# A change to a kernel

A Trainium2 kernel in raw Bass. Each change is traced through the code before it is run; then its result is given, and at the end why.

## The inputs

From the reference program:

~~~python
kernel_name = 'mk_hybrid_d2_jaxref_r8_2926e0'
~~~

The reference program's inputs, by name, type and shape:

~~~text
L0_attn_a_x: float32 [1, 2048, 128]
L0_attn_a_w_qkv: float32 [384, 128]
L0_attn_a_w_out: float32 [128, 128]
L0_attn_a_q_norm_w: float32 [8]
L0_attn_a_k_norm_w: float32 [8]
L0_attn_b_W_qk: float32 [128, 256]
L0_attn_b_b_qk: float32 [256]
L0_attn_b_W_v: float32 [128, 256]
L0_attn_b_b_v: float32 [256]
L0_attn_b_W_g: float32 [128, 256]
L0_attn_b_b_g: float32 [256]
L0_attn_b_W_o: float32 [256, 128]
L0_attn_b_b_o: float32 [128]
L0_ffn_Win: float32 [128, 64]
L0_ffn_bin_: float32 [64]
L0_ffn_W1: float32 [64, 16]
L0_ffn_b1: float32 [64, 16]
L0_ffn_W2: float32 [64, 16]
L0_ffn_b2: float32 [64]
L0_ffn_Wout: float32 [64, 128]
L0_ffn_bout: float32 [128]
L1_attn_a_W_qkv: float32 [384, 128]
L1_attn_a_W_out: float32 [128, 128]
L1_attn_b_time_decay: float32 [128]
L1_attn_b_time_first: float32 [128]
L1_attn_b_time_mix_k: float32 [1, 1, 128]
L1_attn_b_time_mix_v: float32 [1, 1, 128]
L1_attn_b_time_mix_r: float32 [1, 1, 128]
L1_attn_b_Wk: float32 [128, 128]
L1_attn_b_Wv: float32 [128, 128]
L1_attn_b_Wr: float32 [128, 128]
L1_attn_b_Wo: float32 [128, 128]
L1_ffn_ln1_w: float32 [128]
L1_ffn_ln1_b: float32 [128]
L1_ffn_ln2_w: float32 [128]
L1_ffn_ln2_b: float32 [128]
L1_ffn_conv_w: float32 [128, 1, 3]
L1_ffn_attn_w: float32 [128, 384]
L1_ffn_proj_w: float32 [128, 128]
L1_ffn_router_w: float32 [128, 4]
L1_ffn_expert_wv: float32 [4, 128, 1024]
L1_ffn_expert_proj: float32 [4, 512, 128]
~~~

## The kernel

This version passes the check below. Parts that the changes do not touch are left out, as marked.

~~~python
import numpy as np
import concourse.bass as bass
from concourse import mybir
from contextlib import ExitStack
F32 = mybir.dt.float32
BF16 = mybir.dt.bfloat16
ACT = mybir.ActivationFunctionType
ALU = mybir.AluOpType
AX = mybir.AxisListType
T, C, H = 2048, 128, 16
P = 128
NT = T // P
D = C // H
BANK = 512
QC = BANK // P
NQ = T // BANK
# ... lines 17 to 19 left out
SHIFT = 2
VD = 16
HG = 4
# ... lines 23 to 27 left out
    def __init__(self, sem):
        self.sem, self.sent = sem, 0
    def at(self, n):
        return n + self.sent if self.sent else n
    def done(self, n):
        self.sent += n
class Kernel:
    def __init__(self, nc, ctx):
        self.nc, self.ctx, self.counters, self.count = nc, ctx, {}, 0
    def counter(self, name):
        if name not in self.counters:
            self.counters[name] = Counter(self.ctx.enter_context(self.nc.semaphore(name)))
        return self.counters[name]
    def sb(self, name, shape, dtype=F32, ctx=None):
        self.count += 1
        return (ctx or self.ctx).enter_context(self.nc.sbuf_tensor(f"{name}_{self.count}", shape, dtype))
    def ps(self, name, shape, ctx, dtype=F32):
        self.count += 1
        return ctx.enter_context(self.nc.psum_tensor(f"{name}_{self.count}", shape, dtype))
class Chain:
    def __init__(self, eng, counter):
        self.eng, self.counter, self.n = eng, counter, 0
    def __call__(self, ins):
        self.n += 1
        ins.then_inc(self.counter.sem, 1)
        self.eng.wait_ge(self.counter.sem, self.counter.at(self.n))
def bcast(ap, axis, n):
    a = ap.unsqueeze(axis)
    shape = list(a.shape)
    shape[axis] = n
    return a.broadcast_to(shape)
# ... lines 59 to 75 left out
    for sig in stored:
# ... lines 77 to 81 left out
        tp = k.ps("weight_t", [P, BANK], ctx)
        loaded, turned, kept = k.counter("loaded"), k.counter("weights_turned"), k.counter("weights_kept")
# ... lines 84 to 96 left out
            def _(sp):
                with nc.allow_non_contiguous_dma(reason="per-channel vectors"):
                    for dst, src in plain:
                        sp.dma_start(dst, src).then_inc(loaded.sem, 16)
                sp.wait_ge(loaded.sem, loaded.at(16 * len(plain)))
            @block.tensor
            def _(pe):
                pe.wait_ge(loaded.sem, loaded.at(16 * len(plain)))
                for b in range(QC):
                    ins = nc.tensor.transpose(tp[:, b * P:(b + 1) * P], w["raw"][:, b, :], w["ident"][:])
                ins.then_inc(turned.sem, 1)
            @block.scalar
            def _(act):
                act.wait_ge(turned.sem, turned.at(1))
                nc.scalar.copy(w["wT"][:, 0:QC, :].rearrange("p a b -> p (a b)"), tp[:]).then_inc(kept.sem, 1)
            @block.vector
            def _(dve):
                dve.wait_ge(loaded.sem, loaded.at(16 * len(plain)))
                nc.vector.memset(w["mask_row"][:, 0:BANK - P], 0.0).then_inc(kept.sem, 1)
                nc.vector.tensor_copy(w["mask_row"][:, BANK - P:BANK], maskf[:]).then_inc(kept.sem, 1)
                nc.vector.tensor_copy(w["ident16"][:], w["ident"][:]).then_inc(kept.sem, 1)
# ... lines 118 to 161 left out
        at = slice(half * M0, half * M0 + M0)
# ... lines 163 to 171 left out
class RowStats:
    def __init__(self, k, w, src):
        self.nc, self.src, self.raw, self.mv = k.nc, src, w["row_stats"], w["row_mv"]
        self.read, self.ready = k.counter("row_stats_read"), k.counter("row_stats_ready")
# ... lines 176 to 195 left out
    def done(self):
        self.read.done(NQ)
        self.ready.done(NQ)
def load_roots(k, w):
    k.nc.scalar.sqrt(w["root"][:], w["mask_row"][:, 0:1])
class Norm:
    def __init__(self, k, w, src, dst, dst_t, banks, ctx, affine=None, order=tuple(range(NQ)), known=True, twice=False, conv=None, eps=1e-5):
        self.k, self.nc, self.w, self.src, self.dst, self.dst_t = k, k.nc, w, src, dst, dst_t
        self.banks, self.affine, self.order, self.known, self.twice, self.conv, self.eps = banks, affine, order, known, twice, conv, eps
        self.raw, self.mv = w["row_stats"], w["row_mv"]
        self.N = 2 if twice else 1
        self.std, self.rstd, self.shift = (k.sb("ln_" + n, [P, self.N, NT], F32, ctx) for n in ("std", "rstd", "shift"))
        self.step, self.var_ready, self.std_ready, self.scale_ready = (k.counter("ln_" + n) for n in ("step", "var", "std", "scale"))
        self.dve_rows, self.act_rows, self.turned, self.kept = (k.counter("ln_" + n) for n in ("dve_rows", "act_rows", "turned", "kept"))
        self.conv_step, self.convolved, self.first_out = k.counter("conv_step"), k.counter("convolved"), k.counter("first_norm")
        self.conv_steps = 0
    def dve(self, dve, between=None, hook=None):
        nc, mv, std, rstd = self.nc, self.mv, self.std, self.rstd
        chain = Chain(dve, self.step)
# ... lines 215 to 221 left out
        ins = nc.vector.tensor_scalar(std[:, 0], mv[:, :, 1], self.eps, None, ALU.add)
# ... lines 223 to 237 left out
        self.steps = chain.n
# ... lines 239 to 262 left out
    def convolve(self, dve, q):
        nc, at, cw = self.nc, q * BANK, self.w["conv_w"]
        chain = Chain(dve, self.conv_step)
        chain.n = 2 * q
        here = self.conv[:, at:at + BANK]
        dve.wait_ge(self.kept.sem, self.kept.at(q + 1))
# ... lines 269 to 277 left out
    def turn(self, pe, n):
        q = self.order[n]
        pe.wait_ge(self.dve_rows.sem, self.dve_rows.at(n + 1))
        pe.wait_ge(self.act_rows.sem, self.act_rows.at(n + 1))
        for i in range(QC):
            ins = self.nc.tensor.transpose(self.banks[n][:, i * P:(i + 1) * P], self.dst[:, QC * q + i, :], self.w["ident"][:])
        ins.then_inc(self.turned.sem, 1)
    def wait(self, eng, n):
        sig = self.kept if self.conv is None else self.convolved
        eng.wait_ge(sig.sem, sig.at(n + 1))
    def wait_read(self, eng):
        for sig in (self.dve_rows, self.act_rows):
            eng.wait_ge(sig.sem, sig.at(NQ))
    def done(self):
        self.step.done(self.steps)
        for sig in (self.var_ready, self.std_ready, self.scale_ready):
            sig.done(1)
        for sig in (self.dve_rows, self.act_rows, self.turned, self.kept):
            sig.done(NQ)
        if self.conv is not None:
            self.conv_step.done(2 * NQ)
            self.convolved.done(NQ)
        if self.twice:
            self.first_out.done(NQ)
def transpose_stage(k, jobs, ident):
    nc = k.nc
    with ExitStack() as ctx:
        tp = k.ps("turn", [P, 4, BANK], ctx)
        turned, kept = k.counter("turned"), k.counter("turn_kept")
        units = [(src, dst, q) for src, dst in jobs for q in range(src.shape[1] // QC)]
        with nc.Block() as block:
            @block.tensor
            def _(pe):
                for n, (src, dst, q) in enumerate(units):
                    if n >= 4:
                        pe.wait_ge(kept.sem, kept.at(n - 3))
                    for i in range(QC):
                        ins = nc.tensor.transpose(tp[:, n % 4, i * P:(i + 1) * P], src[:, QC * q + i, :], ident[:])
                    ins.then_inc(turned.sem, 1)
            @block.scalar
            def _(act):
                for n, (src, dst, q) in enumerate(units):
                    act.wait_ge(turned.sem, turned.at(n + 1))
                    nc.scalar.copy(dst[:, q * BANK:(q + 1) * BANK], tp[:, n % 4, :]).then_inc(kept.sem, 1)
        turned.done(len(units))
        kept.done(len(units))
def output_stage(k, w, pairs, x, turns=(), norm=None):
    nc = k.nc
    with ExitStack() as ctx:
        src_t = [k.sb(f"turned{n}", [P, T], F32, ctx) for n in range(len(pairs))]
        tp = k.ps("turn", [P, 4, BANK], ctx)
        out = k.ps("project", [P, 4, BANK], ctx)
        turned, kept = k.counter("turned"), k.counter("turn_kept")
        ready, used = k.counter("projected"), k.counter("project_kept")
        stats = RowStats(k, w, x)
        NP = len(pairs)
        units = [(pairs[m][0][:, QC * q:QC * q + QC, :], src_t[m][:, q * BANK:(q + 1) * BANK]) for q in range(NQ) for m in range(NP)]
        units += turns
        with nc.Block() as block:
            @block.tensor
            def _(pe):
                def turn(n):
                    if n >= 4:
                        pe.wait_ge(kept.sem, kept.at(n - 3))
                    if norm and n % NP == 0:
                        pe.wait_ge(norm.scaled.sem, norm.scaled.at(n // NP + 1))
                    for i in range(QC):
                        ins = nc.tensor.transpose(tp[:, n % 4, i * P:(i + 1) * P], units[n][0][:, i, :], w["ident"][:])
                    ins.then_inc(turned.sem, 1)
                def project(q):
                    pe.wait_ge(kept.sem, kept.at((q + 1) * NP))
                    for i in range(QC * q, QC * q + QC):
                        s = i - QC * q
                        for m in range(NP):
                            ins = nc.tensor.matmul(out[:, q, s * C:(s + 1) * C], src_t[m][:, i * P:(i + 1) * P], pairs[m][1],
                                                   start=m == 0, stop=m == NP - 1)
                    ins.then_inc(ready.sem, 1)
                for q in range(NQ):
                    for n in range(q * NP, q * NP + NP):
                        turn(n)
                    if q > 0:
                        project(q - 1)
                for n in range(NQ * NP, len(units)):
                    turn(n)
                project(NQ - 1)
            @block.scalar
            def _(act):
                if norm:
                    norm.act(act)
                for n, (_, dst) in enumerate(units):
                    act.wait_ge(turned.sem, turned.at(n + 1))
                    nc.scalar.copy(dst, tp[:, n % 4, :]).then_inc(kept.sem, 1)
                load_roots(k, w)
            @block.vector
            def _(dve):
                if norm:
                    norm.dve(dve)
                for q in range(NQ):
                    dve.wait_ge(ready.sem, ready.at(q + 1))
                    tiles = x[:, QC * q:QC * q + QC, :]
                    nc.vector.tensor_tensor(tiles, out[:, q, :].rearrange("p (i c) -> p i c", c=C), tiles, ALU.add).then_inc(used.sem, 1)
                    stats.follow(dve, q, used)
        turned.done(len(units))
        kept.done(len(units))
        ready.done(NQ)
        used.done(NQ)
# ... lines 384 to 431 stand in the diff
    half = D // 2
    BANKS = 4
    units = [(job, i) for i in range(NT) for job in jobs]
    NU = len(jobs) * QC
    normed = mode == "norm"
    biased = jobs[0][2] is not None
    with ExitStack() as ctx:
        rest = k.sb("parts_rest", [P, 2, 2, BANK], F32, ctx)
        work = k.sb("rope_work", [P, QC, 2 * C], F32, ctx)
        out = [k.ps(f"project{n}", [P, BANK], ctx) for n in range(BANKS)]
        tp = [k.ps(f"turned_qk{n}", [P, 2, BANK], ctx) for n in range(2)]
        norm = Norm(k, w, banks=[tp[n // 2][:, n % 2, :] for n in range(NQ)], ctx=ctx, **norm)
        loaded = k.counter("rest_loaded")
        projected, evacuated = k.counter("qkv_projected"), k.counter("qkv_evacuated")
        ready, turned = k.counter("qk_ready"), k.counter("qk_turned")
        first_cut, rested, second_cut, last_cut = (k.counter("part_" + n) for n in ("first", "rest", "second", "last"))
        step = k.counter("qk_step")
        stored = parts_stored(k)
# ... lines 450 to 457 left out
        counts = []
        def tiles(c):
# ... lines 460 to 462 left out
        def load_rows(eng, c):
            eng.wait_ge(stored[c].sem, stored[c].at(NS))
            cols = slice(c * BANK, (c + 1) * BANK)
            load_k(eng, rows[1], parts_dram[1], 0, range(PARTS), cols, begun[c])
            load_q(eng, rows[0], parts_dram[0], 0, range(PARTS), cols, begun[c])
        with nc.Block() as block:
            @block.tensor
            def _(pe):
                def project(c):
                    norm.wait(pe, c)
                    for n in range(NU * c, NU * c + NU):
                        (chunks, _, _), i = units[n]
                        if n >= BANKS:
                            pe.wait_ge(evacuated.sem, evacuated.at(n + 1 - BANKS))
                        width = chunks[0][1].shape[-1]
                        for m, (x_t, wgt) in enumerate(chunks):
                            ins = nc.tensor.matmul(out[n % BANKS][:, 0:width], x_t[:, i * P:(i + 1) * P], wgt,
                                                   start=(m == 0), stop=(m == len(chunks) - 1))
                        ins.then_inc(projected.sem, 1)
                def turn(c):
                    pe.wait_ge(ready.sem, ready.at(c + 1))
                    if c == 1:
                        norm.wait(pe, NQ - 1)
                    if c >= 2:
                        pe.wait_ge(rested.sem, rested.at(c - 1))
                    for s in range(2):
                        for i in range(QC):
                            ins = nc.tensor.transpose(tp[c % 2][:, s, i * P:(i + 1) * P], qkv[:, QC * c + i, s * C:(s + 1) * C], w["ident"][:])
                    ins.then_inc(turned.sem, 1)
# ... lines 492 to 502 left out
            def _(act):
                def evacuate(c):
                    for u in range(NU * c, NU * c + NU):
                        (_, dst, _), i = units[u]
                        act.wait_ge(projected.sem, projected.at(u + 1))
                        nc.scalar.copy(dst[:, i, :], out[u % BANKS][:, 0:dst.shape[-1]]).then_inc(evacuated.sem, 1)
                def square(c):
# ... lines 510 to 512 left out
                    nc.scalar.activation(sq[:], qkv[:, tiles(c), 0:2 * C], ACT.Square).then_inc(squared.sem, 1)
# ... lines 514 to 525 left out
                for n in range(NQ):
                    act.wait_ge(turned.sem, turned.at(n + 1))
                    if n >= 2:
                        act.wait_ge(stored[n - 2].sem, stored[n - 2].at(NS))
                    nc.scalar.copy(turned_sb[:, n % 2, :, 0, :], tp[n % 2][:]).then_inc(first_cut.sem, 1)
# ... lines 531 to 537 left out
                    nc.scalar.copy(turned_sb[:, n % 2, :, 1, :], rest[:, n % 2]).then_inc(second_cut.sem, 1)
# ... lines 539 to 543 left out
            def _(dve):
                chain = Chain(dve, step)
                def rotate(c, last):
                    if c > 0:
                        dve.wait_ge(ready.sem, ready.at(c))
# ... lines 549 to 619 left out
            def _(pool):
                with nc.allow_non_contiguous_dma(reason="per-channel vectors"):
                    for dst, src in loads:
                        pool.dma_start(dst, src).then_inc(loaded.sem, 16)
            @block.sync
            def _(sp):
                if rows:
                    pad_rows(sp, w, *rows, padded)
                for c in range(NQ):
                    sp.wait_ge(last_cut.sem, last_cut.at(c + 1))
                    cols = slice(c * BANK, (c + 1) * BANK)
# ... lines 631 to 640 left out
        for sig in (ready, turned, first_cut, rested, second_cut, last_cut):
            sig.done(NQ)
        for sig in stored:
# ... lines 644 to 650 left out
UNITS = [(g, j if g % 2 == 0 else NQ - 1 - j) for g in range(NG) for j in range(NQ)]
LOAD_STEPS = 10
def attention_plan():
    steps = [(u, kt) for u, (_, j) in enumerate(UNITS) for kt in range(QC * (j + 1))]
# ... lines 655 to 657 left out
    for u, (_, j) in enumerate(UNITS):
# ... lines 659 to 668 left out
    ring, at = [], 0
# ... lines 670 to 695 left out
    counts = []
    with ExitStack() as ctx:
        uq, uk = ([first_rows[n], k.sb(f"group_{what}", [P, HG, T], BF16, ctx)] for n, what in enumerate("qk"))
        probs = k.sb("probs", [P, PSLOTS, 2, BANK], F32, ctx)
        v9 = k.sb("v_ones", [P, NT, H, D + 1], F32, ctx)
# ... lines 701 to 719 left out
        v_cleared, v_ready, acc_cleared = k.counter("v_cleared"), k.counter("v_ready"), k.counter("acc_cleared")
# ... lines 721 to 760 left out
            def _(pool):
                nc.gpsimd.memset(v9[:], 1.0).then_inc(v_cleared.sem, 1)
                for n, t in enumerate(DIAG):
                    for hp in range(2):
                        pool.wait_ge(expd.sem, expd.at(2 * t + hp + 1))
                        tile = probs[:, (2 * t + hp) % PSLOTS, :, 0:P]
                        nc.gpsimd.affine_select(tile, tile, [[0, 2], [1, P]], ALU.is_ge, 0.0, base=0, channel_multiplier=-1).then_inc(cut.sem, 1)
# ... lines 768 to 808 left out
                        last = nc.tensor.transpose(ring[n % RBANKS][:, i * P:(i + 1) * P], ot[:, i * P:(i + 1) * P], w["ident"][:])
# ... lines 810 to 930 left out
        for sig in begun:
            sig.done(NL)
        for sig in padded:
# ... lines 934 to 938 left out
        for sig in shift_in:
# ... lines 940 to 949 left out
        for sig in (v_cleared, v_ready, acc_cleared):
            sig.done(1)
def spline_ffn_stage(k, w, xn_t, x, norm):
    nc = k.nc
    HALF = T // 2
    with ExitStack() as ctx:
# ... lines 956 to 960 left out
        norm = Norm(k, w, banks=[out[:, q, :] for q in range(NQ)], ctx=ctx, order=(0, 2, 1, 3), **norm)
# ... lines 962 to 964 left out
        with nc.Block() as block:
# ... lines 966 to 986 left out
            def _(act):
                norm.act(act)
                for c in range(2):
                    act.wait_ge(fed.sem, fed.at(c + 1))
                    nc.scalar.activation(s2[:, c * BANK:(c + 1) * BANK], sp_in[:, c, :], ACT.Identity,
                                         bias=w["bin"][:, 0:1]).then_inc(s_ready.sem, 1)
                act.wait_ge(s_ready.sem, s_ready.at(2))
                for h in range(INNER):
                    if h >= 4:
                        act.wait_ge(summed.sem, summed.at(h - 3))
                    nc.scalar.activation(knot[:, h % 4, :], s2[:], ACT.Relu, bias=w["b1"][:, h:h + 1],
                                         scale=w["W1"][:, h:h + 1]).then_inc(knots.sem, 1)
                load_roots(k, w)
            @block.gpsimd
            def _(pool):
                norm.wait_read(pool)
                nc.gpsimd.tensor_tensor(x[:], x[:], bcast(w["bout"][:], 1, NT), ALU.add).then_inc(biased.sem, 1)
            @block.vector
            def _(dve):
# ... lines 1006 to 1016 left out
                for q in range(NQ):
                    dve.wait_ge(out_ready.sem, out_ready.at(q + 1))
                    part = x[:, QC * q:QC * q + QC, :]
# ... lines 1020 to 1030 left out
def chunk_stage(k, w, kk, v, q_t, k_t, width, keep, out, inner=True):
# ... lines 1032 to 1036 left out
    with ExitStack() as ctx:
# ... lines 1038 to 1056 left out
        with nc.Block() as block:
# ... lines 1058 to 1132 left out
            def _(dve):
                nc.vector.memset(state[:, 0, :], 0.0).then_inc(u_kept.sem, 1)
                def stage_k(i, slot, first=False):
                    if not first:
                        dve.wait_ge(o_ready.sem, o_ready.at(i - (SLOTS - 1)))
                    nc.vector.tensor_copy(ks[:, slot, :], kk[:, bass.ds(i, 1), :]).then_inc(staged_k.sem, 1)
# ... lines 1139 to 1141 left out
                def body(i, slot, first_two=False, early=False, last=False, ahead=True):
                    par = slot % 2
                    if inner:
                        for b in range(NB):
# ... lines 1146 to 1148 left out
                            nc.vector.tensor_tensor(sm[:, par, b, :].rearrange("p (j t) -> p j t", t=P), st_ps[b][:].rearrange("p (j t) -> p j t", t=P),
                                                    bcast(w["keep_kq"][:], 1, QC), ALU.mult).then_inc(masked.sem, 1)
                    if not last:
# ... lines 1152 to 1154 left out
                        nc.vector.tensor_tensor(state[:, (slot + 1) % SLOTS, :], u_ps[:, 0:VW], keep, ALU.mult).then_inc(u_kept.sem, 1)
# ... lines 1156 to 1165 left out
            def _(act):
# ... lines 1167 to 1171 left out
                def copy_pv(i, first=False):
# ... lines 1173 to 1175 left out
                    nc.scalar.copy(ot[:], pv_ps[:]).then_inc(pv_copied.sem, 1)
                def take_out(i, par):
                    act.wait_ge(o_ready.sem, o_ready.at(i + 1))
                    nc.scalar.copy(out[:, bass.ds(i, 1), :], o_ps[par][:, 0:VW]).then_inc(o_used.sem, 1)
# ... lines 1180 to 1182 left out
                def stage_v(i, slot):
                    nc.scalar.copy(vs[:, slot, :, 0:width], v[:, bass.ds(i, 1), :].rearrange("p o (h e) -> p (o h) e", e=width)).then_inc(staged_v.sem, 1)
# ... lines 1185 to 1197 left out
                    body(slot, slot)
                with act.Fori(1, NT // SLOTS - 1) as n:
                    for slot in range(SLOTS):
                        body(SLOTS * n + slot, slot)
                for slot in range(SLOTS):
                    body(NT - SLOTS + slot, slot, more=False)
        staged.done(NS * NT)
        if not inner:
            staged_k.done(NT)
            staged_v.done(NT)
        if inner:
            spread_act.done(NT)
            cleared.done(1)
            pv_ready.done(NT)
            pv_copied.done(NT)
            s_full.done(NB * NT)
            masked.done(NB * NT)
        o_ready.done(NT)
# ... lines 1216 to 1281 stand in the diff
    ACTU = [(i, 0, min(i * P, LONG)) for i in range(5, NT)]
    DVEU = []
    for i in range(1, NT):
        at = 0 if i < 5 else LONG
        while at < i * P:
            DVEU.append((i, at, min(BANK, i * P - at)))
            at += BANK
    ND = NT // QC
    NA, NV = len(ACTU), ND + len(DVEU)
    DRING = 3
    assert NV % DRING == 0
    OW = 32
    with ExitStack() as ctx:
        qm, km = (k.sb(f"head_{n}", [P, 2, T], BF16, ctx) for n in "qk")
        sm = k.sb("own_scores", [P, 2, T], F32, ctx)
        sa = k.sb("own_positive", [P, 2, T], F32, ctx)
        vh = k.sb("ret_v_head", [P, 2, NT, OW], F32, ctx)
        twice = k.sb("twice_sum", [P, OW], F32, ctx)
        ot = k.sb("own_out_turned", [P, BANK], F32, ctx)
        a_ps = [k.ps(f"abs_act_ps{n}", [P, LONG], ctx) for n in range(2)]
        d_ps = [k.ps(f"abs_dve_ps{n}", [P, BANK], ctx) for n in range(DRING)]
        o_ps = k.ps("own_out_ps", [P, BANK], ctx)
        loaded = [k.counter(f"ret_rows_loaded{n}") for n in range(2)]
        a_full, a_used, d_full, d_used = (k.counter("abs_" + n) for n in ("act_full", "act_used", "dve_full", "dve_used"))
        v_ready, abs_ready = k.counter("ret_v_ready"), k.counter("own_abs_ready")
# ... lines 1307 to 1321 left out
        with nc.Block() as block:
            @block.sync
            def _(sp):
                def body(h, par, first=False):
# ... lines 1326 to 1328 left out
                    for a in range(PARTS):
# ... lines 1330 to 1333 left out
                        sp.dma_start(qm[at, par, :], bcast(q_rows[h, a], 0, PARTS)).then_inc(loaded[par].sem, 16)
# ... lines 1335 to 1342 left out
            def _(pool):
# ... lines 1344 to 1346 left out
                nc.gpsimd.memset(part[:], 0.0).then_inc(cleared.sem, 1)
# ... lines 1348 to 1360 left out
                def body(h, par, first=False):
# ... lines 1362 to 1364 left out
                    nc.gpsimd.tensor_copy(vh[:, par, :, 0:VD], v[:, :, bass.ds(h * VD, VD)]).then_inc(v_ready.sem, 1)
# ... lines 1366 to 1369 left out
                nc.gpsimd.tensor_tensor(x[:], x[:], bcast(w["b_o"][:], 1, NT), ALU.add).then_inc(biased.sem, 1)
# ... lines 1371 to 1377 left out
            def _(pe):
                def own_out(h, par, piece, first=False):
                    if piece == 0:
                        pe.wait_ge(v_ready.sem, v_ready.at(h + 1))
# ... lines 1382 to 1394 left out
                        ins = nc.tensor.transpose(o_ps[:, j * P:(j + 1) * P], ot[:, j * P:(j + 1) * P], w["ident"][:])
                    ins.then_inc(o_turned.sem, 1)
                def body(h, turn, par, first=False, second=False):
                    pe.wait_ge(loaded[par].sem, loaded[par].at(turn * NL + NL))
                    for kind, n in order:
                        if kind == "a":
# ... lines 1401 to 1403 left out
                            i, at, width = ACTU[n]
# ... lines 1405 to 1417 left out
                        else:
                            i, at, width = DVEU[n - ND]
# ... lines 1420 to 1436 left out
            def _(act):
# ... lines 1438 to 1443 left out
                def body(h, par, first=False):
                    for n, (i, at, width) in enumerate(ACTU):
# ... lines 1446 to 1448 left out
                        ps = a_ps[(par * NA + n) % 2][:, 0:width]
# ... lines 1450 to 1457 left out
            def _(dve):
# ... lines 1459 to 1467 left out
                def body(h, par, first=False, first_two=False):
                    for n in range(NV):
# ... lines 1470 to 1476 left out
                        else:
                            i, at, width = DVEU[n - ND]
# ... lines 1479 to 1506 left out
class HeadNorm:
    def __init__(self, k, w, part, diag, ret, gate, ctx):
        self.k, self.part, self.diag, self.ret, self.gate = k, part, diag, ret, gate
        self.den = k.sb("ret_den", [P, NT, H], F32, ctx)
        self.sq = k.sb("ret_sq", [P, NT, H * VD], F32, ctx)
        self.ms = k.sb("ret_ms", [P, NT, H], F32, ctx)
        self.step, self.squared, self.ms_ready, self.std_ready, self.scaled = (
            k.counter("ret_" + n) for n in ("step", "squared", "ms", "std", "scaled"))
    def act(self, act):
        nc, ms = self.k.nc, self.ms
        nc.scalar.activation(self.sq[:], self.ret[:], ACT.Square).then_inc(self.squared.sem, 1)
        act.wait_ge(self.ms_ready.sem, self.ms_ready.at(1))
        nc.scalar.sqrt(ms[:], ms[:]).then_inc(self.std_ready.sem, 1)
    def dve(self, dve):
        nc, den, ms, sq = self.k.nc, self.den, self.ms, self.sq
        chain = Chain(dve, self.step)
# ... lines 1523 to 1539 left out
        self.steps = chain.n
    def done(self):
        self.step.done(self.steps)
        for sig in (self.squared, self.ms_ready, self.std_ready):
            sig.done(1)
        self.scaled.done(NQ)
def rwkv_stage(k, w, xn_t, x, norm):
    nc = k.nc
    with ExitStack() as ctx:
# ... lines 1549 to 1552 left out
        num = k.sb("wkv_num", [P, T + 1], F32, ctx)
        den = k.sb("wkv_den", [P, T + 1], F32, ctx)
        grow, add, e1, e2, gap, top, low, seed, ln_low, sig, y_t = (
            k.sb(n, [P, T], F32, ctx) for n in ("carry_factor", "new_factor", "past_factor", "own_factor", "own_gap", "wkv_top",
                                                "wkv_low", "low_seed", "low_ln", "receptance", "rwkv_t"))
        kp, vp = (k.ps(n, [P, NQ, BANK], ctx) for n in ("key_ps", "value_ps"))
        norm = Norm(k, w, banks=[vp[:, q, :] for q in range(NQ)], ctx=ctx, **norm)
        stats = RowStats(k, w, x)
        step, act_step = k.counter("rwkv_step"), k.counter("rwkv_act_step")
# ... lines 1562 to 1564 left out
        low_ready, seeded, sig_ready, y_ready, projected, added = (
            k.counter("rwkv_" + n) for n in ("low", "seeded", "sig", "y", "projected", "added"))
        counts, act_counts = [], []
# ... lines 1568 to 1571 left out
        with nc.Block() as block:
            @block.tensor
            def _(pe):
                def project(n, q, out, fed):
                    at = q * BANK
                    nc.tensor.matmul(out[:, q, :], wa[:, n, :], xn_t[:, at:at + BANK], start=True, stop=False)
                    lag = 1 if q == 0 else 0
                    nc.tensor.matmul(out[:, q, lag:], wb[:, n, :], xn_t[:, at + lag - 1:at + BANK - 1], start=False, stop=True).then_inc(fed.sem, 1)
# ... lines 1580 to 1595 left out
                        ins = nc.tensor.matmul(vp[:, q, i * P:(i + 1) * P], y_t[:, (QC * q + i) * P:(QC * q + i + 1) * P], w["wT"][:, 11, :],
                                               start=True, stop=True)
# ... lines 1598 to 1601 left out
                nc.scalar.activation(wa[:, 0, :], w["wT"][:, 8, :], ACT.Copy, scale=w["mix"][:, 0:1]).then_inc(wa_ready.sem, 1)
# ... lines 1603 to 1605 left out
                    nc.scalar.activation(wa[:, n, :], w["wT"][:, 8 + n, :], ACT.Copy, scale=w["mix"][:, n:n + 1]).then_inc(wa_ready.sem, 1)
# ... lines 1607 to 1625 left out
            def _(dve):
# ... lines 1627 to 1656 left out
                def add_out(q):
                    dve.wait_ge(projected.sem, projected.at(q + 1))
                    tiles = x[:, QC * q:QC * q + QC, :]
# ... lines 1660 to 1664 left out
                        nc.vector.tensor_scalar(wb[:, n, :], w["wT"][:, 8 + n, :], om[:, n:n + 1], None, ALU.mult).then_inc(wb_ready.sem, 1)
# ... lines 1666 to 1692 left out
def experts_stage(k, w, h_t, y, x, norm):
    nc = k.nc
    NF = DFF // P
    with ExitStack() as ctx:
# ... lines 1697 to 1706 left out
        norm = Norm(k, w, banks=[t[:] for t in gp + vp], ctx=ctx, **norm)
        stats = RowStats(k, w, x)
        routed, step, added = k.counter("routed"), k.counter("route_step"), k.counter("moe_added")
        upped, gated, hid_ready, downed, out_used = (k.counter("expert_" + n) for n in ("up", "gate", "hidden", "down", "used"))
        counts = []
        with nc.Block() as block:
# ... lines 1713 to 1748 left out
            def _(pool):
                norm.wait_read(pool)
                nc.gpsimd.tensor_tensor(x[:], x[:], y[:], ALU.add).then_inc(added.sem, 1)
            @block.scalar
            def _(act):
                norm.act(act)
                def body(n, first=False):
                    for g in range(E * NF):
                        act.wait_ge(upped.sem, upped.at(n * (2 * E * NF) + (2 * g + 1)))
                        if not first or g >= 4:
                            act.wait_ge(hid_ready.sem, hid_ready.at(n * (E * NF) + (g - 3)))
                        nc.scalar.activation(gate[:, g % 4, :], gp[g % 2][:], ACT.Silu).then_inc(gated.sem, 1)
                body(0, first=True)
                with act.Fori(1, NQ) as n:
                    body(n)
                load_roots(k, w)
            @block.vector
            def _(dve):
# ... lines 1767 to 1778 left out
                def add_out(n, e):
                    dve.wait_ge(downed.sem, downed.at(n * E + (e + 1)))
                    for s in range(QC):
# ... lines 1782 to 1785 left out
                        nc.vector.scalar_tensor_tensor(xi, op[e % 2][:, s * P:(s + 1) * P], pick[:, bass.ds(i, 1), e % E], xi,
                                                       ALU.mult, ALU.add).then_inc(out_used.sem, 1)
                    if e < 0:
                        block_stats(n)
                def block_stats(n):
                    tiles = [n * QC - QC + s for s in range(QC)]
# ... lines 1792 to 1830 left out
        def _(sp):
            sp.dma_start(out.rearrange("o (t p) c -> p (o t) c", p=P), x[:]).then_inc(stored.sem, 16)
            sp.wait_ge(stored.sem, stored.at(16))
    stored.done(16)
def first_group_rows(k, ctx):
    return [k.sb(f"first_group_{what}", [P, HG, T], BF16, ctx) for what in "qk"]
def turned_parts(k, ctx):
    return k.sb("parts_t", [P, 2, 2, PARTS, BANK], BF16, ctx)
def softmax_layer(k, w, qkv, wo, parts_dram, rows, x, turns=()):
    y = qkv[:, :, 0:C]
    attention_stage(k, w, qkv, parts_dram, rows, float(D) ** -0.5, y)
    output_stage(k, w, [(y, wo)], x, turns)
def spline_layer(k, w, x):
    with ExitStack() as ctx:
        xn = k.sb("xn", [P, NT, C], F32, ctx)
        xn_t = k.sb("xn_t", [P, T], F32, ctx)
        spline_ffn_stage(k, w, xn_t, x, dict(src=x, dst=xn, dst_t=xn_t))
def retention_layer(k, w, x, parts_dram):
    with ExitStack() as ctx:
        qkv = k.sb("ret_qkv", [P, NT, BANK], F32, ctx)
        gate = k.sb("ret_gate", [P, NT, H * VD], F32, ctx)
        parts_t = turned_parts(k, ctx)
        with ExitStack() as inner:
            xn = k.sb("xn", [P, NT, C], F32, inner)
            xn_t = k.sb("xn_t", [P, T], F32, inner)
            jobs = [([(xn_t, w["w_qkv_r"][:])], qkv, w["b_qkv_r"][:]), ([(xn_t, w["w_g"][:])], gate, w["b_g"][:])]
            qkv_stage(k, w, jobs, qkv, parts_dram, "decay", parts_t, dict(src=x, dst=xn, dst_t=xn_t))
        part = k.sb("abs_part", [P, H, NT, 3], F32, ctx)
        diag = k.sb("abs_diag", [P, H, NT], F32, ctx)
        ret = k.sb("ret_out", [P, NT, H * VD], F32, ctx)
        with ExitStack() as inner:
            q_t = k.sb("ret_q_t", [P, T], F32, inner)
            transpose_stage(k, [(qkv[:, :, 0:C], q_t)], w["ident"])
            chunk_stage(k, w, qkv[:, :, C:2 * C], qkv[:, :, 2 * C:], q_t, None, VD, w["bd16"][:], ret, inner=False)
        retention_heads_stage(k, w, qkv[:, :, 2 * C:], parts_dram, part, diag, ret, gate, x)
        output_stage(k, w, [(gate[:, :, b * C:(b + 1) * C], w["w_o_r"][:, b, :]) for b in range(2)], x,
                     norm=HeadNorm(k, w, part, diag, ret, gate, ctx))
def linear_layer(k, w, x):
# ... lines 1869 to 1886 stand in the diff
        xn = k.sb("xn", [P, NT, C], F32, ctx)
        rwkv_stage(k, w, xn_t, x, dict(src=x, dst=xn, dst_t=xn_t))
def conv_moe_layer(k, w, x, parts_dram):
    nc = k.nc
    with ExitStack() as ctx:
        y = k.sb("moe_y", [P, NT, C], F32, ctx)
        with ExitStack() as inner:
            qkv = k.sb("qkv", [P, NT, 3 * C], F32, inner)
            rows, parts_t = first_group_rows(k, inner), turned_parts(k, inner)
            with ExitStack() as first:
                h = k.sb("ln1", [P, NT, C], F32, first)
                h_t = k.sb("ln1_t", [P, T], F32, first)
                hc_t = k.sb("conv_t", [P, T], F32, first)
                norm = dict(src=x, dst=h, dst_t=h_t, affine=(w["ln1_w"], w["ln1_b"]), twice=True, conv=hc_t)
                qkv_stage(k, w, [([(hc_t, w["attn_w"][:])], qkv, None)], qkv, parts_dram, "rope", parts_t, norm, rows=rows, first_norm=y)
            softmax_layer(k, w, qkv, w["proj_w"][:], parts_dram, rows, y)
        with ExitStack() as inner:
            h = k.sb("ln2", [P, NT, C], F32, inner)
            h_t = k.sb("ln2_t", [P, T], F32, inner)
            experts_stage(k, w, h_t, y, x, dict(src=y, dst=h, dst_t=h_t, affine=(w["ln2_w"], w["ln2_b"])))
def build(nc, d, out):
    ctx = ExitStack()
    with ctx:
        k = Kernel(nc, ctx)
        w = {name: k.sb(name, shape, dtype) for name, shape, dtype in [
            ("X", [P, NT, C], F32), ("wT", [P, 12, C], F32), ("ident", [P, P], F32), ("ident16", [P, P], BF16),
# ... lines 1913 to 1929 left out
        with ExitStack() as inner:
            w["raw"] = k.sb("raw_weights", [P, 12, C], F32, inner)
            qkv = k.sb("qkv", [P, NT, 3 * C], F32, inner)
            rows, parts_t = first_group_rows(k, inner), turned_parts(k, inner)
            with ExitStack() as first:
                xn = k.sb("xn", [P, NT, C], F32, first)
                xn_t = k.sb("xn_t", [P, T], F32, first)
# ... lines 1937 to 1949 left out
def shape_constants():
# ... lines 1951 to 1954 left out
    def tiles(a):
# ... lines 1956 to 1991 left out
~~~

## The check

Each version is built for the chip and then run in the instruction-level simulator with its race detector on. The run must end, and the outputs must be finite and agree with the reference within bounds. A version can fail by a data race, a semaphore race, a deadlock, NaN or inf, wrong values, a read of memory that it has not written, or a refusal by the build. The simulator fills memory that was never written with NaN and refuses most reads of bytes that still belong to an earlier tile. The race detector takes semaphore waits and drains, with what follows from them, as order. Queue order serves between TensorE's matmuls and transposes, except in the row-tile case below; on another engine it does not order a compute instruction's write after an earlier compute instruction's read, whatever the distance. It also counts as data races, when nothing orders them, two engines on one PSUM bank and 32-partition quadrant, reads included; two matmuls from different row tiles of one tiling mode into one bank and quadrant; and two Pool instructions in which different Q7 cores both read or both write the same 16 partitions, the cores being counted from each operand's start partition. A wait on an engine's compute instruction covers its earlier compute instructions. Most reads of SBUF or PSUM bytes last written under another tensor's name are refused, padding included.

## Change 1, to the kernel above

~~~diff
--- before.py
+++ after.py
@@ -384,48 +384,97 @@
         stats.done()
         if norm:
             norm.done()
-def project_stage(k, w, jobs, norm):
+def linear_project_stage(k, w, wgt, kk, v9, q_t, k_t, norm):
     nc = k.nc
+    PAIR = 2
+    NH = NT // PAIR
+    BLOCK = BANK // (PAIR * P)
     with ExitStack() as ctx:
-        BANKS = 4
-        out = k.ps("project", [P, BANKS, BANK], ctx)
+        low = k.sb("elu_exp", [P, 2, PAIR, 2 * C], F32, ctx)
+        qq = k.sb("lin_q", [P, NT, C], F32, ctx)
+        out = k.ps("project", [P, 2, PAIR, BANK], ctx)
         tp = k.ps("ln_t", [P, NQ, BANK], ctx)
         norm = Norm(k, w, banks=[tp[:, q, :] for q in range(NQ)], ctx=ctx, **norm)
-        ready, kept = k.counter("projected"), k.counter("project_kept")
-        units = [(job, i) for i in range(NT) for job in jobs]
+        projected, clipped, exped = k.counter("projected"), k.counter("elu_clipped"), k.counter("elu_exp")
+        q_ready, k_ready, v_ready, ones = k.counter("lin_q_ready"), k.counter("lin_k_ready"), k.counter("v9_ready"), k.counter("v9_ones")
+        turned, kept = k.counter("turned"), k.counter("turn_kept")
         with nc.Block() as block:
+            @block.gpsimd
+            def _(pool):
+                nc.gpsimd.memset(v9[:], 1.0).then_inc(ones.sem, 1)
             @block.tensor
             def _(pe):
-                norm.turn(pe, 0)
-                for n, ((chunks, dst, bias), i) in enumerate(units):
-                    if n % (QC * len(jobs)) == 0:
-                        if i // QC + 1 < NQ:
-                            norm.turn(pe, i // QC + 1)
-                        norm.wait(pe, i // QC)
-                    if n >= BANKS:
-                        pe.wait_ge(kept.sem, kept.at(n + 1 - BANKS))
-                    width = chunks[0][1].shape[-1]
-                    for c, (x_t, wgt) in enumerate(chunks):
-                        ins = nc.tensor.matmul(out[:, n % BANKS, 0:width], x_t[:, i * P:(i + 1) * P], wgt,
-                                               start=(c == 0), stop=(c == len(chunks) - 1))
-                    ins.then_inc(ready.sem, 1)
+                def project(n):
+                    norm.wait(pe, n // BLOCK)
+                    if n >= 2:
+                        pe.wait_ge(k_ready.sem, k_ready.at(n - 1))
+                        pe.wait_ge(v_ready.sem, v_ready.at(n - 1))
+                    for i in range(PAIR):
+                        t = PAIR * n + i
+                        ins = nc.tensor.matmul(out[:, n % 2, i, 0:3 * C], norm.dst_t[:, t * P:(t + 1) * P], wgt, start=True, stop=True)
+                    ins.then_inc(projected.sem, 1)
+                def turn(c):
+                    pe.wait_ge(k_ready.sem, k_ready.at(BLOCK * (c + 1)))
+                    if c == 0:
+                        pe.wait_ge(norm.kept.sem, norm.kept.at(NQ))
+                    if c >= 2:
+                        pe.wait_ge(kept.sem, kept.at(2 * (c - 1)))
+                    for s, src in enumerate((qq, kk)):
+                        for i in range(QC):
+                            ins = nc.tensor.transpose(tp[:, 2 * (c % 2) + s, i * P:(i + 1) * P], src[:, QC * c + i, :], w["ident"][:])
+                        ins.then_inc(turned.sem, 1)
+                for n in range(NQ):
+                    norm.turn(pe, n)
+                for c in range(NQ):
+                    for n in range(BLOCK * c, BLOCK * c + BLOCK):
+                        project(n)
+                    if c > 0:
+                        turn(c - 1)
+                turn(NQ - 1)
             @block.scalar
             def _(act):
+                def keep(c):
+                    cols = slice(c * BANK, (c + 1) * BANK)
+                    for s, (dst, scale) in enumerate(((q_t, float(D) ** -0.5), (k_t, 1.0))):
+                        act.wait_ge(turned.sem, turned.at(2 * c + s + 1))
+                        nc.scalar.activation(dst[:, cols], tp[:, 2 * (c % 2) + s, :], ACT.Copy, scale=scale).then_inc(kept.sem, 1)
                 norm.act(act)
+                for n in range(NH):
+                    act.wait_ge(clipped.sem, clipped.at(n + 1))
+                    nc.scalar.activation(low[:, n % 2], low[:, n % 2], ACT.Exp).then_inc(exped.sem, 1)
+                    if n == 0:
+                        act.wait_ge(ones.sem, ones.at(1))
+                    tiles = slice(PAIR * n, PAIR * n + PAIR)
+                    nc.scalar.copy(v9[:, tiles, :].rearrange("p t (h e) -> p t h e", e=D + 1)[:, :, :, 0:D],
+                                   out[:, n % 2, :, 2 * C:3 * C].rearrange("p t (h d) -> p t h d", d=D)).then_inc(v_ready.sem, 1)
+                    if n >= BLOCK and n % BLOCK == BLOCK - 1:
+                        keep(n // BLOCK - 1)
+                keep(NQ - 1)
             @block.vector
             def _(dve):
+                def clip(n):
+                    dve.wait_ge(projected.sem, projected.at(n + 1))
+                    if n >= 2:
+                        dve.wait_ge(q_ready.sem, q_ready.at(n - 1))
+                        dve.wait_ge(k_ready.sem, k_ready.at(n - 1))
+                    nc.vector.tensor_scalar(low[:, n % 2], out[:, n % 2, :, 0:2 * C], 0.0, None, ALU.min).then_inc(clipped.sem, 1)
+                def grow(n):
+                    tiles = slice(PAIR * n, PAIR * n + PAIR)
+                    dve.wait_ge(exped.sem, exped.at(n + 1))
+                    for s, (dst, ready) in enumerate(((qq, q_ready), (kk, k_ready))):
+                        cols = slice(s * C, (s + 1) * C)
+                        nc.vector.scalar_tensor_tensor(dst[:, tiles, :], out[:, n % 2, :, cols], 0.0, low[:, n % 2, :, cols], ALU.max, ALU.add).then_inc(ready.sem, 1)
                 norm.dve(dve)
-                for n, ((chunks, dst, bias), i) in enumerate(units):
-                    width = chunks[0][1].shape[-1]
-                    dve.wait_ge(ready.sem, ready.at(n + 1))
-                    o = out[:, n % BANKS, 0:width]
-                    if bias is not None:
-                        ins = nc.vector.tensor_tensor(dst[:, i, :], o, bias, ALU.add)
-                    else:
-                        ins = nc.vector.tensor_copy(dst[:, i, :], o)
-                    ins.then_inc(kept.sem, 1)
-        ready.done(len(units))
-        kept.done(len(units))
+                for n in range(NH):
+                    clip(n)
+                    if n > 0:
+                        grow(n - 1)
+                grow(NH - 1)
+        for sig in (projected, clipped, exped, q_ready, k_ready, v_ready):
+            sig.done(NH)
+        ones.done(1)
+        turned.done(2 * NQ)
+        kept.done(2 * NQ)
         norm.done()
 def qkv_stage(k, w, jobs, qkv, parts_dram, mode, turned_sb, norm, loads=(), rows=None, first_norm=None):
     nc = k.nc
@@ -1216,66 +1265,26 @@
         o_used.done(NT)
         u_ready.done(NT)
         u_kept.done(NT)
-def linear_features_stage(k, w, qkv, v9):
-    nc = k.nc
-    with ExitStack() as ctx:
-        low = k.sb("elu_exp", [P, NT, 2 * C], F32, ctx)
-        clipped, exped, step, v_step = k.counter("elu_clipped"), k.counter("elu_exp"), k.counter("elu_step"), k.counter("v9_step")
-        v_act = k.counter("v9_act")
-        SHARE = 10
-        counts = []
-        with nc.Block() as block:
-            @block.vector
-            def _(dve):
-                chain = Chain(dve, step)
-                for n in range(2):
-                    nc.vector.tensor_scalar(low[:, :, n * C:(n + 1) * C], qkv[:, :, n * C:(n + 1) * C], 0.0, None, ALU.min).then_inc(clipped.sem, 1)
-                for n in range(2):
-                    dve.wait_ge(exped.sem, exped.at(n + 1))
-                    part = qkv[:, :, n * C:(n + 1) * C]
-                    chain(nc.vector.scalar_tensor_tensor(part, part, 0.0, low[:, :, n * C:(n + 1) * C], ALU.max, ALU.add))
-                chain(nc.vector.tensor_scalar(qkv[:, :, 0:C], qkv[:, :, 0:C], float(D) ** -0.5, None, ALU.mult))
-                counts.append(chain.n)
-            @block.scalar
-            def _(act):
-                for n in range(2):
-                    act.wait_ge(clipped.sem, clipped.at(n + 1))
-                    part = low[:, :, n * C:(n + 1) * C]
-                    nc.scalar.activation(part, part, ACT.Exp).then_inc(exped.sem, 1)
-                act.wait_ge(v_step.sem, v_step.at(1))
-                for i in range(SHARE, NT):
-                    ins = nc.scalar.copy(v9[:, i, :].rearrange("p (h e) -> p h e", e=D + 1)[:, :, 0:D],
-                                         qkv[:, i, 2 * C:3 * C].rearrange("p (h d) -> p h d", d=D))
-                ins.then_inc(v_act.sem, 1)
-            @block.gpsimd
-            def _(pool):
-                nc.gpsimd.memset(v9[:], 1.0).then_inc(v_step.sem, 1)
-                pool.wait_ge(v_step.sem, v_step.at(1))
-                for i in range(SHARE):
-                    ins = nc.gpsimd.tensor_copy(v9[:, i, :].rearrange("p (h e) -> p h e", e=D + 1)[:, :, 0:D],
-                                                qkv[:, i, 2 * C:3 * C].rearrange("p (h d) -> p h d", d=D))
-                ins.then_inc(v_step.sem, 1)
-        clipped.done(2)
-        exped.done(2)
-        step.done(counts[0])
-        v_step.done(2)
-        v_act.done(1)
-def linear_divide_stage(k, num, y):
-    nc = k.nc
-    with ExitStack() as ctx:
-        den = k.sb("linear_den", [P, NT, H], F32, ctx)
-        step = k.counter("linear_divide")
-        counts = []
-        with nc.Block() as block:
-            @block.vector
-            def _(dve):
-                chain = Chain(dve, step)
-                n = num[:].rearrange("p t (h e) -> p t h e", e=D + 1)
-                chain(nc.vector.tensor_scalar(den[:], n[:, :, :, D], 1e-6, None, ALU.max))
-                chain(nc.vector.reciprocal(den[:], den[:]))
-                chain(nc.vector.tensor_tensor(y.rearrange("p t (h d) -> p t h d", d=D), n[:, :, :, 0:D], bcast(den[:], 3, D), ALU.mult))
-                counts.append(chain.n)
-        step.done(counts[0])
+class LinearDivide:
+    def __init__(self, k, num, y, ctx):
+        self.k, self.num, self.y = k, num, y
+        self.den = k.sb("linear_den", [P, NT, H], F32, ctx)
+        self.step, self.scaled = k.counter("linear_divide"), k.counter("linear_divided")
+    def act(self, act):
+        pass
+    def dve(self, dve):
+        nc, den = self.k.nc, self.den
+        chain = Chain(dve, self.step)
+        n = self.num[:].rearrange("p t (h e) -> p t h e", e=D + 1)
+        chain(nc.vector.tensor_scalar(den[:], n[:, :, :, D], 1e-6, None, ALU.max))
+        chain(nc.vector.reciprocal(den[:], den[:]))
+        for q in range(NQ):
+            tiles = slice(QC * q, QC * q + QC)
+            nc.vector.tensor_tensor(self.y[:, tiles, :].rearrange("p t (h d) -> p t h d", d=D), n[:, tiles, :, 0:D], bcast(den[:, tiles], 3, D), ALU.mult).then_inc(self.scaled.sem, 1)
+        self.steps = chain.n
+    def done(self):
+        self.step.done(self.steps)
+        self.scaled.done(NQ)
 def retention_heads_stage(k, w, v, parts_dram, part, diag, ret, gate, x):
     nc = k.nc
     LONG = 2 * BANK
@@ -1869,18 +1878,14 @@
     with ExitStack() as ctx:
         xn_t = k.sb("xn_t", [P, T], F32, ctx)
         with ExitStack() as inner:
-            qkv = k.sb("lin_qkv", [P, NT, 3 * C], F32, inner)
+            kk = k.sb("lin_k", [P, NT, C], F32, inner)
             v9 = k.sb("v9", [P, NT, H * (D + 1)], F32, inner)
+            q_t, k_t = (k.sb(f"lin_{n}_t", [P, T], F32, inner) for n in "qk")
             with ExitStack() as first:
                 xn = k.sb("xn", [P, NT, C], F32, first)
-                project_stage(k, w, [([(xn_t, w["wT"][:, 4:7, :].rearrange("p b c -> p (b c)"))], qkv, None)], dict(src=x, dst=xn, dst_t=xn_t))
-            linear_features_stage(k, w, qkv, v9)
-            q_t = xn_t
-            k_t = k.sb("lin_k_t", [P, T], F32, inner)
-            transpose_stage(k, [(qkv[:, :, 0:C], q_t), (qkv[:, :, C:2 * C], k_t)], w["ident"])
-            chunk_stage(k, w, qkv[:, :, C:2 * C], v9, q_t, k_t, D + 1, w["bd9"][:], v9)
-            linear_divide_stage(k, v9, qkv[:, :, 0:C])
-            output_stage(k, w, [(qkv[:, :, 0:C], w["wT"][:, 7, :])], x)
+                linear_project_stage(k, w, w["wT"][:, 4:7, :].rearrange("p b c -> p (b c)"), kk, v9, q_t, k_t, dict(src=x, dst=xn, dst_t=xn_t))
+            chunk_stage(k, w, kk, v9, q_t, k_t, D + 1, w["bd9"][:], v9)
+            output_stage(k, w, [(kk, w["wT"][:, 7, :])], x, norm=LinearDivide(k, v9, kk, inner))
 def rwkv_layer(k, w, x):
     with ExitStack() as ctx:
         xn_t = k.sb("xn_t", [P, T], F32, ctx)
~~~

### Trace

1. The diff in order.
   - `project_stage` becomes `linear_project_stage`. It has `low` [P,2,2,256], `qq` [P,16,128], PSUM `out` [P,2,2,512] and `tp` [P,4,512], and new counters `projected`, `elu_clipped`, `elu_exp`, `lin_q_ready`, `lin_k_ready`, `v9_ready`, `v9_ones`, `turned`, `turn_kept`.
   - Pool memsets `v9`. PE projects pairs of tiles and turns q and k. ACT does Exp, the v copy and `keep`. DVE does `clip` and `grow`.
   - `linear_features_stage` and `linear_divide_stage` go. `LinearDivide` enters, hooked into `output_stage` as `norm`.
   - `linear_layer` allocates `kk`, `v9`, `q_t` and `k_t`, and calls the new stages.

2. Shapes. PAIR = 2, NH = 8, BLOCK = 512/256 = 2. `out` takes 2*2*2 KiB = 8 KiB and `tp` takes 8 KiB, so all 16 KiB of PSUM and exactly 8 banks are used. Each matmul writes `0:3*C` = 384 fp32, inside one bank. `out[:, n % 2]` is a pair of banks: call them 0,1 for even n and 2,3 for odd n. In SBUF `lin_qkv` (24 KiB per partition) and a 16 KiB `low` are gone; `kk`, `qq` and `q_t` at 8 KiB each and a 4 KiB `low` come in. No growth of concern.

3. Operand rules. `scalar_tensor_tensor(dst, out[...], 0.0, low[...])` has one PSUM tensor input and one SBUF input, which is legal for VectorE. ScalarE reads `out` across two banks in one instruction, which trn2 allows. Pool touches only `v9` in SBUF. The v copy has patterns p,t,h,d = [128,2,16,8] on both sides. Nothing is refused here.

4. Can PE overwrite a slot still being read? `project(n)` waits `k_ready.at(n - 1)` and `v_ready.at(n - 1)`. For n = 2 both are 1: `grow(0)`'s second instruction, which covers `clip(0)` and the q half on DVE, and the v copy of pair 0 on ACT. For n = 7 both are 6, pair 5, the same slot. These waits close PE against both readers.

5. `low`: `clip(2)` waits `q_ready` 1 and `k_ready` 1, so `grow(0)` has finished reading slot 0. Exp(0) follows `clipped` 1, and `grow(0)` follows `exped` 1. Each hand-over is waited on.

6. Do two readers meet in one bank of `out`? ACT per trip does:
   - `act.wait_ge(clipped.sem, clipped.at(n + 1))`
   - Exp on `low`, `.then_inc(exped.sem, 1)`
   - the copy reading `out[:, n % 2, :, 2 * C:3 * C]`.

   DVE's `grow(n)` does `dve.wait_ge(exped.sem, exped.at(n + 1))` and then reads `out[:, n % 2, :, cols]`, columns 0:128 and 128:256. Both read the same two banks over all 128 partitions; only the columns differ.

7. Trip n = 0 by hand. PE fills banks 0,1, `projected` = 1. DVE runs `clip(0)`, `clipped` = 1. ACT runs Exp(0), `exped` = 1, waits `ones` 1, and copies v from banks 0,1. DVE runs `clip(1)` on banks 2,3, then `grow(0)` once `exped` is 1, reading banks 0,1. Does anything put the v copy before `grow(0)`? DVE never waits on `v_ready`; only PE does. `projected` 2, which `clip(1)` awaits, comes from `project(1)`, which has no `v_ready` wait since n < 2. Does anything put `grow(0)` before the v copy? ACT's waits there are `clipped` 1 and `ones` 1; neither follows from `grow(0)`. The pair is unordered.

8. Middle trip n = 3, banks 2,3. `clip(4)` before `grow(3)` needs `projected` 5, so `project(4)` had `v_ready` 3: pairs 0 to 2 only. The v copy of pair 3 is signalled as `v_ready` 4 and `grow(3)` does not depend on it. ACT's copy of pair 3 awaits `clipped` 4, which precedes `grow(3)`. Unordered again. The last trip is the same: `grow(7)` waits `exped` 8, and the copy of pair 7 comes after that Exp.

9. Does reading alone matter? By the Trainium skill's PSUM rules, ScalarE and VectorE on one bank and quadrant at the same time collide, reads against reads and disjoint columns included. The check also counts reads. The overlap is likely too: Exp's increment releases `grow`, and the v copy comes right after that Exp in ACT's queue.

10. Is `clip` also exposed? `clip(n)` finishes before the v copy of pair n through `clipped`. `clip(n + 2)` follows `project(n + 2)`, which awaited that v copy. Closed; only `grow` is open.

11. `tp`: `turn(0)` awaits `norm.kept.at(NQ)`, so all four norm banks are read out. `turn(2)` awaits `kept` 2, both halves of `keep(0)`; `turn(3)` awaits 4. Within `turn(c)`, q and k lie in separate banks, so PE writing one while ACT reads the other is clean. `turn(c)` awaits `k_ready` 2(c+1), which also covers `qq`.

12. Deadlock? `turn(0)` is issued after `project(3)`; `keep(0)` comes on ACT after the v copy of pair 3. `project(4)` needs `v_ready` 3 and `k_ready` 3, given by `grow(2)` after `clip(3)`. `turn(2)` needs only `keep(0)`. No cycle appears. Each new counter is raised by one engine only, and the `done` totals match: 8 for the pair counters, 8 for `turned` and `kept`, 1 for `ones`.

13. Values. `max(x,0) + exp(min(x,0))` is kept, and the q scale moves into `ACT.Copy, scale=scale` on the way to `q_t`. `v9` ones are written before the first v copy by the wait on `ones`, and the queue's later copies come behind it.

14. `LinearDivide`: `den` passes through `Chain` waits, then four pieces raise `scaled`. PE in `output_stage` awaits `norm.scaled.at(n // NP + 1)` with NP = 1, so `kk` quarters are written before they are turned. The inner Block code of `chunk_stage` is partly left out; nothing printed there opens a fault.

15. Weighing: one fault stands, ScalarE's v copy and VectorE's `grow` on the same PSUM banks with no order, from the first pair on and on every trip. Build and progress look sound, so the race detector is expected to report a PSUM bank conflict first.

Verdict before the run: it fails with a data race (chance of passing: 4 in 100).

### Result

The version failed with a data race.

~~~text
PsumBankConflict: PSUM bank conflict (core 0): DVE READ(project_167) and the earlier Activation READ(project_167) both use PSUM bank 0, partitions 0-31, and nothing orders them: the earlier instruction is Activation instruction #720 and engine DVE is only synchronized with Activation instructions through #719.
Prior Instruction I-10103 : ACT TensorCopy wait:S[v9_ones]>=1 out=[dt.float32@v9_161_set:[[2304, 128], [9, 32], [1, 8]]] in=[dt.float32@project_167_set+256:[[2048, 128], [512, 2], [1, 128]]]  update:S[v9_ready]++1
Current Instruction I-10165 : DVE TensorScalarPtr wait:S[elu_exp]>=1 out=[dt.float32@lin_q_166_set:[[2048, 128], [1, 256]]] in=[dt.float32@project_167_set:[[2048, 128], [512, 2], [1, 128]], 0, dt.float32@elu_exp_165_set:[[1024, 128], [256, 2], [1, 128]]] op0=AluOpType.max reverse0=False op1=AluOpType.add reverse1=False apply_transpose=False is_tensor_scalar_addr=False is_scalar_tensor_tensor=True is_tensor_tensor_scan=False negate_second_output=False  update:S[lin_q_ready]++1
~~~

## Trying a fix

Steps 6 to 9 found it: Activation #720, the `v9_ready` copy, and the DVE read under `elu_exp` >= 1 share bank 0 of `project_167`; DVE knows only #719. `grow` must await its pair's copy. Waiting there spares ACT a wait on DVE.

~~~diff
--- before.py
+++ after.py
@@ -462,4 +462,5 @@
                     tiles = slice(PAIR * n, PAIR * n + PAIR)
                     dve.wait_ge(exped.sem, exped.at(n + 1))
+                    dve.wait_ge(v_ready.sem, v_ready.at(n + 1))
                     for s, (dst, ready) in enumerate(((qq, q_ready), (kk, k_ready))):
                         cols = slice(s * C, (s + 1) * C)
~~~

With `v_ready` n + 1 awaited, both reads in `grow(n)` follow the v copy of pair n, on every trip. The copy needs only `clipped` n + 1 and `ones`, both given before `grow(n)`, and it precedes `keep` in ACT's queue, so no cycle arises: `turn(0)` needs `k_ready` 2, reachable after `project(2)`. No count changes. What remains is a fault hidden behind this one, in `LinearDivide` or the partly printed `chunk_stage`; a pass is likely. Chance of passing: 88 in 100.

The patched version passed the check.

The pass, in the simulator and not on a chip, confirms that the added wait ends the conflict. It cures the fault: `grow(n)` reads the banks once ACT has left them. Given up is an Exp-only start of `grow(n)`. A `k_ready` n + 1 wait before ACT's copy would be another place; it was not run. "The copy needs only" omits ACT's queue: the copy of pair 4 stands behind `keep(0)`, which awaits `turned`. That still makes no cycle: `turn(0)` needs `k_ready` 2 from `grow(1)`, which awaits no copy after that of pair 1.

## Why change 1 failed

The deciding rule stands in the check and on the Trainium skill's PSUM page: two engines on one bank and quadrant at once collide, reads and disjoint columns included. Before the change DVE alone evacuated `out`, and v was copied from `qkv` in SBUF. A chip would be harmed whenever the reads overlap: the page measured `PSUM_COLLISION`, status 1004 and mostly wrong data for such readers. This kernel on a chip: not run.

The trace in hindsight. The forecast was right. Steps 6 and 7 decided it, and the message confirms their pair. Steps 8 and 10 recount correctly. Slips in steps 1 and 12 do not touch the forecast. Step 1 calls all nine counters new, though `projected`, `elu_clipped`, `elu_exp`, `turned` and `turn_kept` are names that the code before the change already used. Step 12 says that `turn(2)` needs only `keep(0)`, though it also waits for `k_ready` 6. In the same step `grow(2)` gives only `k_ready` 3; `v_ready` 3 comes from ACT's copy of pair 2. The patched version keeps the waits of steps 4, 5, 11 and 12, and its pass settles those doubts for the simulator. Step 14 notes that part of `chunk_stage` is left out.

To carry over. When two engines access one PSUM bank and 32-partition quadrant, reading or writing, check that a wait or a drain, or what follows from them, orders the two accesses, even where their columns are disjoint; otherwise lay out the data so that each engine has its own bank or quadrant.
